# A change to a kernel

A Trainium2 kernel in raw Bass. Each change is traced through the code before it is run; then its result is given, and at the end why.

## The inputs

From the reference program:

~~~python
kernel_name = 'mk_adaln_d1_jaxref_r8_2db6c0'
_drawn_inputs = setup_inputs
def setup_inputs(seed: int=0):
    np.random.seed(seed)
    _w = jnp.asarray
    def _L0_attn_setup():
        import jax, jax.numpy as jnp
        import numpy as np
        BH = 32
        BW = 32
        key = jax.random.key(seed)
        k1, k2, k3, k4 = jax.random.split(key, 4)
        B, S, K, N = (2, 256, 512, 512)
        data = jax.random.normal(k1, (B, S, K), dtype=jnp.float32)
        weight = jax.random.normal(k2, (N, K), dtype=jnp.float32) * 0.02
        bias = jax.random.normal(k3, (N,), dtype=jnp.float32) * 0.02
        Nb, Kb = (N // BH, K // BW)
        block_on = jax.random.uniform(k4, (Nb, Kb)) < 0.3
        mask = jnp.repeat(jnp.repeat(block_on, BH, axis=0), BW, axis=1).astype(jnp.int32)
        return {'data': data, 'mask': mask, 'weight': weight, 'bias': bias}
    _L0_attn_in = _L0_attn_setup()
    def _L0_ffn_setup():
        import jax, jax.numpy as jnp
        import numpy as np
        DIM = 512
        HID = 1376
        R = 16
        SCALING = 32.0 / 16.0
        def _lora_linear(x, w, a, b):
            base = jnp.einsum('bsd,od->bso', x, w)
            low = jnp.einsum('bsr,or->bso', jnp.einsum('bsd,rd->bsr', x, a), b)
            return base + low * SCALING
        key = jax.random.key(seed)
        ks = jax.random.split(key, 10)
        s_in = 1.0 / np.sqrt(DIM)
        s_hid = 1.0 / np.sqrt(HID)
        return {'x': jax.random.normal(ks[0], (4, 256, DIM), jnp.float32), 'w1': jax.random.normal(ks[1], (HID, DIM), jnp.float32) * s_in, 'w3': jax.random.normal(ks[2], (HID, DIM), jnp.float32) * s_in, 'w2': jax.random.normal(ks[3], (DIM, HID), jnp.float32) * s_hid, 'lora_A1': jax.random.normal(ks[4], (R, DIM), jnp.float32) * s_in, 'lora_B1': jax.random.normal(ks[5], (HID, R), jnp.float32) * 0.02, 'lora_A3': jax.random.normal(ks[6], (R, DIM), jnp.float32) * s_in, 'lora_B3': jax.random.normal(ks[7], (HID, R), jnp.float32) * 0.02, 'lora_A2': jax.random.normal(ks[8], (R, HID), jnp.float32) * s_hid, 'lora_B2': jax.random.normal(ks[9], (DIM, R), jnp.float32) * 0.02}
    _L0_ffn_in = _L0_ffn_setup()
    _L0_c = _w((lambda *s: np.random.randn(*s).astype(np.float32) * 0.05)(2, 512))
    _L0_wmod = _w((lambda *s: np.random.randn(*s).astype(np.float32) * 0.05)(512, 6 * 512) * 512 ** (-0.5))
    _d = {'L0_attn_data': _L0_attn_in['data'], 'L0_attn_mask': _L0_attn_in['mask'], 'L0_attn_weight': _L0_attn_in['weight'], 'L0_attn_bias': _L0_attn_in['bias'], 'L0_ffn_w1': _L0_ffn_in['w1'], 'L0_ffn_w3': _L0_ffn_in['w3'], 'L0_ffn_w2': _L0_ffn_in['w2'], 'L0_ffn_lora_A1': _L0_ffn_in['lora_A1'], 'L0_ffn_lora_B1': _L0_ffn_in['lora_B1'], 'L0_ffn_lora_A3': _L0_ffn_in['lora_A3'], 'L0_ffn_lora_B3': _L0_ffn_in['lora_B3'], 'L0_ffn_lora_A2': _L0_ffn_in['lora_A2'], 'L0_ffn_lora_B2': _L0_ffn_in['lora_B2'], 'L0_c': _L0_c, 'L0_wmod': _L0_wmod}
    _x0 = _d['L0_attn_data']
    _d['L0_attn_data'] = jax.random.normal(jax.random.fold_in(jax.random.key(seed), 1), (2, 512, 512), dtype=_x0.dtype)
    del _x0
    return _d
def setup_inputs(seed=0):
    import zlib
    import numpy as np
    out = dict(_drawn_inputs(seed))
    spreads = {}
    factors = {'L0_attn_bias': 8.0}
    for name, (base, spread) in spreads.items():
        noise = np.random.default_rng([zlib.crc32(name.encode()), seed]).standard_normal(out[name].shape)
        drawn = base * np.exp(spread * noise) if base else spread * noise
        out[name] = jnp.asarray(drawn.astype(out[name].dtype))
    for name, factor in factors.items():
        out[name] = (out[name] * factor).astype(out[name].dtype)
    return out
~~~

## The kernel

This version passes the check below. Parts that the changes do not touch are left out, as marked.

~~~python
from contextlib import ExitStack
import numpy as np
import concourse.bass as bass
from concourse import mybir
P = 128
ALU = mybir.AluOpType
ACT = mybir.ActivationFunctionType
AX = mybir.AxisListType
F32 = mybir.dt.float32
F32R = mybir.dt.float32r
I32 = mybir.dt.int32
B, S, D, HID, R = 2, 512, 512, 1376, 16
# ... lines 13 to 16 left out
KT = D // P
T = S // P
TILES = B * T
NORMS = 2 * TILES
HT = -(-HID // P)
WIDTH = [min(P, HID - j * P) for j in range(HT)]
NB = D // BLOCK
HALF = D // 2
SLOTS = 4
# ... lines 26 to 28 left out
QUAD = 32
SHIFT_A, SCALE_A, GATE_A, SHIFT_F, SCALE_F, GATE_F = range(6)
# ... lines 31 to 36 left out
LORA_CUTS = [(LORA_B13, LORA_B13 + 2 * P), (LORA_A13, LORA_A2 + P), (LORA_B2, LORA_B13),
             (LORA_B13 + 2 * P, LORA_A13), (LORA_A2 + P, LORA_COLS)]
LORA_A = (1, 4)
# ... lines 40 to 56 stand in the diff
            jobs.append(("turn", STEP_TURN[s]))
    return jobs
SIDE_JOBS = side_jobs()
SIDE = {job: n for n, job in enumerate(SIDE_JOBS)}
def build(nc, x, mask, weight, bias, ffn, lora, c, wmod_a, wmod, identity, consts, out):
    x_rows = x.rearrange("(b p t) d -> b p t d", b=B, p=P)
    out_rows = out.rearrange("b (p t) d -> b p t d", p=P)
    wmod_rows = wmod.rearrange("(k p) n -> p k n", p=P)
    with ExitStack() as ctx:
        def sb(name, shape, dt=F32, at=ctx):
            return at.enter_context(nc.sbuf_tensor(name, shape, dt))
        def sem(name):
            return ctx.enter_context(nc.semaphore(name))
        xt = sb("xt", [P, B, T, D])
        ht_hi = [sb(f"ht_hi{b}", [P, KT, S], F32R) for b in range(B)]
        ht_lo = [sb(f"ht_lo{b}", [P, KT, S], F32R) for b in range(B)]
        work = sb("work", [P, T, D])
# ... lines 74 to 78 left out
        gates_f = sb("gates_f", [P, HALF])
        parts = sb("parts", [P, LORA_COLS], F32R)
        b13 = sb("b13", [P, 2, P], F32R)
        shift = sb("shift", [P, 2, KT, B])
        one_plus = sb("one_plus", [P, 2, KT, B])
        stats = sb("stats", [P, 2, 6])
# ... lines 85 to 91 stand in the diff
                up_hi.append(sb(f"w13_hi{j}", [P, KT, 2, WIDTH[j]], F32R, at))
                up_lo.append(sb(f"w13_lo{j}", [P, KT, 2, WIDTH[j]], F32R, at))
                down_hi.append(sb(f"w2_hi{j}", [P, D], F32R, at))
# ... lines 95 to 97 left out
        with ExitStack() as early:
            mask_sb = sb("mask_sb", [P, KT, D], I32, at=early)
            wa = sb("wa", [P, KT, D], at=early)
            mask_part = sb("mask_part", [P, KT * NB], at=early)
            block_on = sb("block_on", [P, KT * NB], at=early)
            ct = sb("ct", [P, KT, B], at=early)
            silu_c = sb("silu_c", [P, KT, 2, QUAD], at=early)
            bias_raw = sb("bias_raw", [QUAD + 1, D], at=early)
            mod_rows = sb("mod_rows", [P, HALF], at=early)
            gates_a = sb("gates_a", [P, HALF], at=early)
# ... lines 108 to 114 left out
            const = sb("const", [P, CONST_COLS], at=early)
            lora_raw = sb("lora_raw", [P, LORA_RAW], at=early)
            ident = sb("ident", [P, P], at=early)
        weight_tiles(range(EARLY_TILES, HT), ctx)
        mid = [wa[:, t] for t in range(T)]
        gate_row_a = [mask_sb[:, b].bitcast(F32) for b in range(B)]
        acc = [ctx.enter_context(nc.psum_tensor(f"acc{t}", [P, D], F32)) for t in range(T)]
        up_a = ctx.enter_context(nc.psum_tensor("up_a", [P, S], F32))
        up_b = ctx.enter_context(nc.psum_tensor("up_b", [P, S], F32))
        side = [ctx.enter_context(nc.psum_tensor(f"side{n}", [P, 512], F32)) for n in range(2)]
        c_loaded = sem("c_loaded")
        const_loaded = sem("const_loaded")
        ident_loaded = sem("ident_loaded")
        bias_loaded = sem("bias_loaded")
        x_loaded = [[sem(f"x_loaded{b}_{t}") for t in range(T)] for b in range(B)]
# ... lines 130 to 132 left out
        wmod_ga_loaded = sem("wmod_ga_loaded")
        wmod_f_loaded = sem("wmod_f_loaded")
        wmod_gf_loaded = sem("wmod_gf_loaded")
# ... lines 136 to 144 left out
        half_on_ready = sem("half_on_ready")
        parts_high_ready = sem("parts_high_ready")
        parts_ready = sem("parts_ready")
        mask_summed = sem("mask_summed")
        mask_out = sem("mask_out")
        block_on_ready = sem("block_on_ready")
# ... lines 151 to 154 left out
        col_a_ready = sem("col_a_ready")
        mod_out = sem("mod_out")
        mod_rows_ready = sem("mod_rows_ready")
        cols_out = sem("cols_out")
        cols_ready = sem("cols_ready")
        gate_out = sem("gate_out")
# ... lines 161 to 166 stand in the diff
        exponent_ready = sem("exponent_ready")
        variance_ready = sem("variance_ready")
        rstd_ready = sem("rstd_ready")
        centre_ready = sem("centre_ready")
        normed = sem("normed")
        normed_by_act = sem("normed_by_act")
        turned = sem("turned")
        h_ready = sem("h_ready")
# ... lines 175 to 178 left out
        attn_gated = sem("attn_gated")
        x1_by_pool = sem("x1_by_pool")
        x1_by_dve = sem("x1_by_dve")
        b13_ready = sem("b13_ready")
        merge_out = sem("merge_out")
        merged = sem("merged")
# ... lines 185 to 199 left out
        def weight_parts(r):
            j, n = divmod(r, 3)
            if n < 2:
                half = slice(n * KT // 2, (n + 1) * KT // 2)
                src = raw[:, r % SLOTS, 0:KT * WIDTH[j]].rearrange("p (k m n) -> p k m n", k=KT // 2, m=2)
                return src, up_hi[j][:, half], up_lo[j][:, half]
            return raw[0:WIDTH[j], r % SLOTS], down_hi[j][0:WIDTH[j]], down_lo[j][0:WIDTH[j]]
        def lora_place(n):
# ... lines 208 to 218 stand in the diff
        def x1_done(n):
            by_pool = sum(m in X1_POOL for m in range(n + 1))
            return (x1_by_pool, by_pool) if n in X1_POOL else (x1_by_dve, n + 1 - by_pool)
        def x2_done(n):
# ... lines 223 to 229 stand in the diff
                row = (2 * b + half) * QUAD
                queue.dma_start(dst[:, half * HALF:(half + 1) * HALF],
                                (gates_a, gates_f)[n][row:row + 1].unsqueeze(1).broadcast_to([1, P, HALF])
                                ).then_inc(gate_row_loaded[n][b], 16)
        block = ctx.enter_context(nc.Block())
        @block.sync
        def _(sp):
            def load_x(b):
                for t in range(T):
                    sp.dma_start(xt[:, b, t], x_rows[b, :, t]).then_inc(x_loaded[b][t], 16)
# ... lines 240 to 242 left out
            def load_lora(n):
                lo, hi = LORA_CUTS[n]
                if n == LORA_EARLY:
                    sp.wait_ge(parts_ready, LORA_EARLY)
                sp.dma_start(lora_place(n), lora[:, lo:hi]).then_inc(lora_loaded[n], 16)
            def load_mod(lo, hi, loaded):
                sp.dma_start(wmod_sb[:, :, (lo - GATE_A) * D:(hi - GATE_A) * D], wmod_rows[:, :, lo * D:hi * D]
                             ).then_inc(loaded, 16)
            load_x(0)
            for k in range(KT):
                sp.dma_start(wmod_a_sb[:, k], wmod_a[k]).then_inc(wmod_a_loaded[k], 16)
# ... lines 254 to 262 stand in the diff
                    load_lora(2)
                elif r == 4:
                    for n in range(LORA_EARLY, len(LORA_CUTS)):
# ... lines 266 to 269 left out
            for b in range(B):
                sp.wait_ge(*((down_gated, T) if b else (gates_ready, 2)))
                load_gates(sp, 1, b)
            for n in range(TILES):
                sp.wait_ge(*x2_done(n))
                sp.dma_start(out_rows[n // T, :, n % T], xt[:, n // T, n % T]).then_inc(stored, 16)
            sp.wait_ge(stored, 16 * TILES)
        @block.gpsimd
        def _(pool):
            nc.gpsimd.memset(silu_c[:], 0.0).then_inc(silu_c_cleared, 1)
# ... lines 280 to 282 left out
            def root(n, count):
# ... lines 284 to 288 left out
                nc.gpsimd.tensor_tensor(rstd[:, at], rstd[:, at], exponent[:, 0:count], ALU.pow
                                        ).then_inc(rstd_ready, count)
            def low(q):
                i, k = divmod(q, KT)
                b, _ = PASSES[i]
                pool.wait_ge(high_ready, q + 1)
                if q < CHUNKS:
                    pool.wait_ge(h_ready, q + 1)
                    src, tile = hbuf[:, q % 2], (slice(None), k)
                else:
                    src = work[:, k].rearrange("p (k s) -> p k s", k=KT)
                    tile = (slice(None), slice(None), slice(k * P, (k + 1) * P))
                nc.gpsimd.tensor_tensor(ht_lo[b][tile], src, f32(ht_hi[b][tile]), ALU.subtract
                                        ).then_inc(low_by_pool, 1)
            def spread(j):
                w = WIDTH[j]
                pool.wait_ge(parts_ready, 1 if j < 2 else len(LORA_CUTS))
                pool.wait_ge(half_on_ready, 1)
                if j:
                    pool.wait_ge(merge_out, 3 * (j - 1) + 2)
                for n in range(2):
                    nc.gpsimd.tensor_scalar(b13[:, n, 0:w],
                                            f32(parts[:, LORA_B13 + j * P:LORA_B13 + j * P + w]),
                                            half_on[:, n:n + 1], None, ALU.mult).then_inc(b13_ready, 1)
            def add_x1(n):
                b, t = divmod(n, T)
                pool.wait_ge(attn_gated, n + 1)
                nc.gpsimd.tensor_tensor(xt[:, b, t], mid[n % T], xt[:, b, t], ALU.add).then_inc(x1_by_pool, 1)
            def add_x2(n):
                b, t = divmod(n, T)
                pool.wait_ge(down_gated, n + 1)
                nc.gpsimd.tensor_tensor(xt[:, b, t], work[:, t], xt[:, b, t], ALU.add).then_inc(x2_by_pool, 1)
# ... lines 321 to 323 left out
            pool.wait_ge(rstd_ready, 2)
            pool.wait_ge(bias_high_ready, 2)
            nc.gpsimd.tensor_tensor(bias_parts[QUAD:QUAD + 1], bias_raw[QUAD:QUAD + 1],
# ... lines 327 to 353 stand in the diff
            spread(6)
            low(13)
            spread(7)
            low(14)
            spread(8)
            low(15)
            spread(9)
            spread(10)
# ... lines 362 to 365 left out
        def _(act):
            act.dma_start(ident[:], identity).then_inc(ident_loaded, 16)
            act.dma_start(ct[:], c).then_inc(c_loaded, 16)
            act.dma_start(const[:], consts).then_inc(const_loaded, 16)
            for row in range(2):
                act.dma_start(bias_raw[row * QUAD:row * QUAD + 1], bias[row:row + 1]).then_inc(bias_loaded, 16)
            act.wait_ge(c_loaded, 16)
            act.wait_ge(silu_c_cleared, 1)
            nc.scalar.activation(silu_c[:, :, 0, 0:B], ct[:], ACT.Silu).then_inc(silu_c_ready, 1)
            nc.scalar.activation(silu_c[:, :, 1, 0:1], ct[:, :, 1:2], ACT.Silu).then_inc(silu_c_ready, 1)
            act.wait_ge(bias_loaded, 32)
            act.wait_ge(bias_cleared, 1)
            for row in range(2):
                at = slice(row * QUAD, row * QUAD + 1)
# ... lines 380 to 391 stand in the diff
                return shift[:, second, k, b:b + 1], one_plus[:, second, k, b:b + 1]
            def high(q):
                i, k = divmod(q, KT)
                b, second = PASSES[i]
                act.wait_ge(turned, q + 1)
                if second:
                    act.wait_ge(cols_ready, 1)
                    act.wait_ge(attn_out, T * (b + 1))
                else:
                    act.wait_ge(col_a_ready, k + 1)
                bias_col, scale = columns_of(q)
                nc.scalar.activation(ht_hi[b][:, k], turn_bank(q)[:], ACT.Identity, bias=bias_col, scale=scale
                                     ).then_inc(high_ready, 1)
            def whole(q):
                act.wait_ge(high_ready, q + 1)
                if q >= 2:
                    act.wait_ge(*low_done(q - 2))
                bias_col, scale = columns_of(q)
                nc.scalar.activation(hbuf[:, q % 2], turn_bank(q)[:], ACT.Identity, bias=bias_col, scale=scale
                                     ).then_inc(h_ready, 1)
            def modulate_tile(t):
                b, second = PASSES[3]
                act.wait_ge(turned, CHUNKS + t + 1)
                act.wait_ge(cols_ready, 1)
                src = side[SIDE[("turn", t)] % 2]
                for k in range(KT):
                    last = nc.scalar.activation(
                        work[:, t, k * P:(k + 1) * P], src[:, k * P:(k + 1) * P], ACT.Identity,
                        bias=shift[:, second, k, b:b + 1], scale=one_plus[:, second, k, b:b + 1])
                last.then_inc(h_ready, 1)
                act.wait_ge(h_ready, CHUNKS + t + 1)
                act.wait_ge(attn_out, TILES)
                nc.scalar.activation(ht_hi[b][:, :, t * P:(t + 1) * P], work[:, t].rearrange("p (k s) -> p k s", k=KT),
                                     ACT.Copy).then_inc(high_ready, 1)
            def weight_high(r):
                act.wait_ge(merged, r + 1)
                src, dst, _ = weight_parts(r)
                nc.scalar.activation(dst, src, ACT.Copy).then_inc(w_high_ready, 1)
            def gate_abs(n):
                act.wait_ge(gate_out, n + 1)
                if n:
                    act.wait_ge(gates_ready, 1)
                nc.scalar.activation(g[:, 0:HALF], gate_bank(n)[:, 0:HALF], ACT.Abs, scale=2.0
                                     ).then_inc(gate_abs_ready, 1)
            def lora_high(n):
                lo, hi = LORA_CUTS[n]
                act.wait_ge(lora_loaded[n], 16)
                nc.scalar.activation(parts[:, lo:hi], lora_place(n), ACT.Copy).then_inc(parts_high_ready, 1)
# ... lines 440 to 445 stand in the diff
            high(1)
            masked_weight_high(1)
            whole(1)
            masked_weight_high(2)
            high(2)
# ... lines 451 to 478 stand in the diff
                more = s + 1 < HT
                act.wait_ge(h1_out, s + 1)
                if s:
                    act.wait_ge(g_low_ready, s)
                else:
                    act.wait_ge(gates_ready, 2)
                nc.scalar.activation(g[0:w], up_a[0:w], ACT.Silu).then_inc(silu_ready, 1)
                if s == 0:
                    for n in range(LORA_EARLY, len(LORA_CUTS)):
                        lora_high(n)
# ... lines 489 to 492 left out
                nc.scalar.activation(g_hi[s % 2][0:w], g[0:w], ACT.Copy).then_inc(g_high_ready, 1)
# ... lines 494 to 498 left out
        def _(dve):
            nc.vector.memset(f32(ht_lo[1][:, 0]), 1.0).then_inc(warm_ready, 1)
            def moment(n):
                i, t = divmod(n, T)
# ... lines 503 to 509 left out
                nc.vector.bn_stats(stats[:, n % 2], xt[:, b, t]).then_inc(stats_ready, 1)
                dve.wait_ge(stats_ready, n + 1)
                nc.vector.bn_aggr(moments[:, n], stats[:, n % 2]).then_inc(moments_ready, 1)
            def norm(n):
                i, t = divmod(n, T)
                b, _ = PASSES[i]
                dve.wait_ge(rstd_ready, n + 1)
                if i:
# ... lines 518 to 527 stand in the diff
                dve.wait_ge(high_ready, q + 1)
                dve.wait_ge(h_ready, q + 1)
                nc.vector.tensor_tensor(ht_lo[b][:, k], hbuf[:, q % 2], f32(ht_hi[b][:, k]), ALU.subtract
                                        ).then_inc(low_by_dve, 1)
            def columns_a(k):
                dve.wait_ge(col_a_out, k + 1)
                at = k * 2 * B
                nc.vector.tensor_copy(shift[:, 0, k], up_b[:, at:at + B])
                nc.vector.tensor_scalar(one_plus[:, 0, k], up_b[:, at + B:at + 2 * B], 1.0, None, ALU.add
# ... lines 537 to 543 stand in the diff
            def mask_sum(k):
                dve.wait_ge(mask_loaded[k], 16)
# ... lines 546 to 548 left out
            def mask_weight(k):
                blocks = slice(k * NB, (k + 1) * NB)
                dve.wait_ge(mask_out, k + 1)
                nc.vector.tensor_scalar(block_on[:, blocks], up_a[:, blocks], 0.0, None, ALU.is_gt
                                        ).then_inc(block_on_ready, 1)
                dve.wait_ge(block_on_ready, k + 1)
                dve.wait_ge(wa_loaded[k], 16)
                tile = wa[:, k].rearrange("p (n c) -> p n c", c=BLOCK)
                nc.vector.tensor_tensor(tile, tile, block_on[:, blocks].unsqueeze(2).broadcast_to([P, NB, BLOCK]),
                                        ALU.mult).then_inc(wa_masked, 1)
# ... lines 559 to 561 left out
            def gates_of(n):
                dst = (gates_a, gates_f)[n]
                dve.wait_ge(gate_abs_ready, n + 1)
                nc.vector.tensor_scalar(dst[:], gate_bank(n)[:, 0:HALF], 0.0, -0.5, ALU.is_ge, ALU.add
                                        ).then_inc(gate_sign_ready, 1)
                dve.wait_ge(gate_sign_ready, n + 1)
                nc.vector.scalar_tensor_tensor(dst[:], g[:, 0:HALF], 2 * GATE_MIN, dst[:], ALU.max, ALU.mult
                                               ).then_inc(gates_ready, 1)
            def lora_part(n):
                lo, hi = LORA_CUTS[n]
                keep = KEEP_A if n in LORA_A else KEEP_B
                dve.wait_ge(parts_high_ready, n + 1)
                nc.vector.scalar_tensor_tensor(parts[:, lo:hi], f32(parts[:, lo:hi]), const[:, keep:keep + 1],
                                               lora_place(n), ALU.mult, ALU.add).then_inc(parts_ready, 1)
# ... lines 576 to 582 stand in the diff
            def add_x1(n):
                b, t = divmod(n, T)
                dve.wait_ge(attn_gated, n + 1)
                nc.vector.tensor_tensor(xt[:, b, t], mid[n % T], xt[:, b, t], ALU.add).then_inc(x1_by_dve, 1)
            def merge(r):
                src, _, _ = weight_parts(r)
                rows = WIDTH[r // 3] if r % 3 == 2 else P
                cols = D if r % 3 == 2 else KT * WIDTH[r // 3]
                dve.wait_ge(raw_loaded[r % SLOTS], 16 * (r // SLOTS + 1))
                dve.wait_ge(merge_out, r + 1)
                w = raw[0:rows, r % SLOTS, 0:cols]
                nc.vector.scalar_tensor_tensor(w, merge_bank(r)[0:rows, 0:cols], SCALING, w,
                                               ALU.mult, ALU.add).then_inc(merged, 1)
            def weight_low(r):
                src, high, low_part = weight_parts(r)
                dve.wait_ge(w_high_ready, r + 1)
                nc.vector.tensor_tensor(low_part, src, f32(high), ALU.subtract).then_inc(w_ready, 1)
            def down_end(n):
                b, t = divmod(n, T)
                dve.wait_ge(down_out, n + 1)
                dve.wait_ge(gate_row_loaded[1][b], 32)
                if b:
                    dve.wait_ge(*x2_done(n - T))
                nc.vector.tensor_tensor(work[:, t], acc[t][:], gate_row[:], ALU.mult).then_inc(down_gated, 1)
                if n in X2_POOL:
# ... lines 608 to 613 stand in the diff
            moment(3)
# ... lines 615 to 622 stand in the diff
            masked_weight_low(0)
            columns_a(1)
            mask_weight(1)
            low(0)
# ... lines 627 to 632 left out
            columns_a(3)
            mask_weight(3)
# ... lines 635 to 665 stand in the diff
            for s in range(B * HT):
                w = WIDTH[s % HT]
# ... lines 668 to 670 left out
                if s == 1:
                    for n in range(LORA_EARLY, len(LORA_CUTS)):
                        lora_part(n)
                if more:
                    merge(3 * (s + 1))
                    merge(3 * (s + 1) + 1)
# ... lines 677 to 680 left out
                nc.vector.tensor_tensor(g[0:w], up_b[0:w], g[0:w], ALU.mult).then_inc(g_ready, 1)
# ... lines 682 to 689 left out
                if s in (1, 2):
                    n = 3 * T + 2 * (s - 1)
                    norm(n)
                    norm(n + 1)
# ... lines 694 to 698 left out
        @block.tensor
        def _(pe):
# ... lines 701 to 732 stand in the diff
            def mod_column(k):
                pe.wait_ge(wmod_a_loaded[k], 16)
                if k:
                    pe.wait_ge(col_a_ready, k)
                for v in range(2):
                    at = (2 * k + v) * B
                    for i in range(KT):
                        last = nc.tensor.matmul(up_b[:, at:at + B], wmod_a_sb[:, k, i, v], silu_c[:, i, 0, 0:B],
                                                start=(i == 0), stop=(i == KT - 1))
# ... lines 742 to 766 stand in the diff
                if k:
                    pe.wait_ge(block_on_ready, k)
                nc.tensor.matmul(up_a[:, blocks], const[:, BLOCK_ONES:BLOCK_ONES + P], mask_part[:, blocks],
# ... lines 770 to 775 left out
            def attend(b, k, m):
                if m == 0:
                    pe.wait_ge(high_ready, KT * b + k + 1)
                    if b == 0:
                        pe.wait_ge(wa_high_ready, k + 1)
                elif m == 1:
                    if b == 0:
                        pe.wait_ge(wa_ready, k + 1)
                else:
                    pe.wait_ge(*low_done(KT * b + k))
                h, w = ((ht_hi, wa_hi), (ht_hi, wa_lo), (ht_lo, wa_hi))[m]
                for t in range(T):
                    nc.tensor.matmul(acc[t][:], h[b][:, k, t * P:(t + 1) * P], w[k][:], start=False, stop=False)
            def attend_last(b):
                k = KT - 1
                pe.wait_ge(high_ready, KT * (b + 1))
                if b == 0:
                    pe.wait_ge(wa_ready, KT)
                pe.wait_ge(*low_done(KT * b + k))
                for t in range(T):
                    tile = slice(t * P, (t + 1) * P)
                    nc.tensor.matmul(acc[t][:], ht_hi[b][:, k, tile], wa_hi[k][:], start=False, stop=False)
                    nc.tensor.matmul(acc[t][:], ht_hi[b][:, k, tile], wa_lo[k][:], start=False, stop=False)
                    nc.tensor.matmul(acc[t][:], ht_lo[b][:, k, tile], wa_hi[k][:], start=False, stop=True
                                     ).then_inc(attn_out, 1)
            def merge(r):
# ... lines 802 to 810 stand in the diff
                if n < 2:
                    pe.wait_ge(b13_ready, 2 * (j + 1))
                    for k in range(KT // 2):
                        at = LORA_A13 + (n * KT // 2 + k) * P
                        last = nc.tensor.matmul(dst[:, k * 2 * w:(k + 1) * 2 * w], parts[:, at:at + P],
                                                b13[:, :, 0:w], start=True, stop=True)
                else:
                    at, b2 = LORA_A2 + (j // 2) * P, LORA_B2 + j % 2 * D
                    last = nc.tensor.matmul(dst[0:w], parts[:, at:at + w], parts[:, b2:b2 + D], start=True, stop=True)
                last.then_inc(merge_out, 1)
            def up(s, n, dst, signal):
                b, j = divmod(s, HT)
                w = WIDTH[j]
                pe.wait_ge(w_high_ready, 3 * j + 2)
                for m, (w_part, h) in enumerate([(up_hi, ht_hi), (up_lo, ht_hi), (up_hi, ht_lo)]):
                    if m == 1:
                        pe.wait_ge(w_ready, 3 * j + 2)
                    for k in range(KT):
# ... lines 829 to 832 left out
                        last = nc.tensor.matmul(dst[0:w], w_part[j][:, k, n], h[b][:, k],
                                                start=(m == 0 and k == 0), stop=(m == 2 and k == KT - 1))
                last.then_inc(signal, 1)
            def down(s, t):
# ... lines 837 to 845 left out
                last = nc.tensor.matmul(acc[t][:], lo, down_hi[j][0:w], start=False, stop=(j == HT - 1))
                if j == HT - 1:
                    last.then_inc(down_out, 1)
# ... lines 849 to 853 left out
            pe.wait_ge(const_loaded, 16)
# ... lines 855 to 859 left out
            turn(0)
            turn(1)
            mod_column(1)
            mask_blocks(1)
            attend(0, 0, 0)
            attend(0, 0, 1)
            mod_column(2)
            mask_blocks(2)
            attend(0, 0, 2)
            turn(2)
            attend(0, 1, 0)
            attend(0, 1, 1)
            mod_column(3)
# ... lines 873 to 908 stand in the diff
                more = s + 1 < HT
                if s == HT:
                    pe.wait_ge(high_ready, CHUNKS + T)
                    pe.wait_ge(low_by_pool, CHUNKS + T - len(LOW_DVE))
                pe.wait_ge(*((silu_ready, s) if s else (h_ready, CHUNKS - 1)))
                up(s, 0, up_a, h1_out)
                if more and s != 1:
                    merge(3 * (s + 1))
                    merge(3 * (s + 1) + 1)
                pe.wait_ge(*((g_ready, s) if s else (h_ready, CHUNKS)))
                up(s, 1, up_b, h3_out)
                if s == 1:
                    pe.wait_ge(parts_ready, len(LORA_CUTS))
                    merge(3 * (s + 1))
                    merge(3 * (s + 1) + 1)
# ... lines 924 to 932 left out
def launch_inputs(x, mask, weight, bias, w1, w3, w2, a1, b1, a3, b3, a2, b2, c, wmod):
# ... lines 934 to 943 left out
    for n, (a, b) in enumerate(((a1, b1), (a3, b3))):
        rows = slice(n * RANKS, (n + 1) * RANKS)
# ... lines 946 to 949 left out
        at = LORA_A2 + (j // 2) * P
        lora[(j % 2) * RANKS:(j % 2 + 1) * RANKS, at:at + w] = stack(a2[:, j * P:j * P + w])
    p = np.arange(P)
    consts = np.zeros((P, CONST_COLS), np.float32)
    consts[:, BLOCK_ONES:BLOCK_ONES + P] = p[:, None] // BLOCK == p // BLOCK
    consts[:, KEEP_B] = -(p // (2 * R) % 2)
# ... lines 956 to 961 stand in the diff
        "weight": by_feature(weight.T),
        "bias": np.tile(bias, (2, 1)),
# ... lines 964 to 969 left out
        "consts": consts,
# ... lines 971 to 988 left out
~~~

## The check

Each version is built for the chip and then run in the instruction-level simulator with its race detector on. The run must end, and the outputs must be finite and agree with the reference within bounds. A version can fail by a data race, a semaphore race, a deadlock, NaN or inf, wrong values, a read of memory that it has not written, or a refusal by the build. The simulator fills memory that was never written with NaN and refuses most reads of bytes that still belong to an earlier tile. The race detector takes semaphore waits and drains, with what follows from them, as order. Queue order serves between TensorE's matmuls and transposes, except in the row-tile case below; on another engine it does not order a compute instruction's write after an earlier compute instruction's read, whatever the distance. It also counts as data races, when nothing orders them, two engines on one PSUM bank and 32-partition quadrant, reads included; two matmuls from different row tiles of one tiling mode into one bank and quadrant; and two Pool instructions in which different Q7 cores both read or both write the same 16 partitions, the cores being counted from each operand's start partition. A wait on an engine's compute instruction covers its earlier compute instructions. Most reads of SBUF or PSUM bytes last written under another tensor's name are refused, padding included.

## Change 1, to the kernel above

~~~diff
--- before.py
+++ after.py
@@ -40,17 +40,18 @@
 LORA_RAW = sum(hi - lo for lo, hi in LORA_CUTS[0:LORA_EARLY])
 BLOCK_ONES, KEEP_B, KEEP_A = 0, P, P + 1
 HALF_ON = P + 2
-CONST_COLS = P + 4
+SELECT = P + 4
+CONST_COLS = P + 6
 PASSES = [(0, 0), (1, 0), (0, 1), (1, 1)]
 CHUNKS = 12
 LOW_DVE = (0, 8, 9, 10, 11)
-X1_POOL = (1, 3, 4, 5, 6, 7)
+X1_POOL = (0, 1, 4, 5, 6, 7)
 X2_POOL = (0, 1, 2, T, T + 2)
 STEP_TURN = {3: 0, 4: 1, 5: 2, 6: 3}
 MERGES = [("merge", r) for r in range(3 * HT)]
 FIRST_MERGES = 2
 def side_jobs():
-    jobs = [("gate", 1), MERGES[2]]
+    jobs = [MERGES[2]]
     for s in range(HT):
         jobs += MERGES[3 * (s + 1):3 * (s + 2)]
         if s in STEP_TURN:
@@ -85,7 +86,7 @@
         moments = sb("moments", [P, NORMS, 2])
         rstd = sb("rstd", [P, NORMS])
         exponent = sb("exponent", [P, T])
-        centre = sb("centre", [P, T])
+        centre = sb("centre", [P, 2 * T])
         half_on = sb("half_on", [P, 2])
         def weight_tiles(js, at):
             for j in js:
@@ -161,6 +162,8 @@
         gate_abs_ready = sem("gate_abs_ready")
         gate_sign_ready = sem("gate_sign_ready")
         gates_ready = sem("gates_ready")
+        gate_spread = sem("gate_spread")
+        gate_copied = sem("gate_copied")
         gate_row_loaded = [[sem(f"gate_row_loaded{n}_{b}") for b in range(B)] for n in range(2)]
         stats_ready = sem("stats_ready")
         moments_ready = sem("moments_ready")
@@ -208,11 +211,9 @@
             start = sum(hi - lo for lo, hi in LORA_CUTS[n // LORA_EARLY * LORA_EARLY:n])
             return lora_raw[:, start:start + LORA_CUTS[n][1] - LORA_CUTS[n][0]]
         def turn_bank(q):
-            return side[q % 2] if q < 2 * KT else (up_a, up_b)[q % 2]
+            return (up_a, up_b)[q % 2] if 2 * KT <= q < 2 * KT + 2 else side[q % 2]
         def merge_bank(r):
-            return (up_a, up_b)[r] if r < FIRST_MERGES else side[SIDE[("merge", r)] % 2]
-        def norm_done(i, t):
-            return (normed_by_act, t + 1) if i == 1 else (normed, T * (i - (i > 1)) + t + 1)
+            return (up_b, up_a)[r] if r < FIRST_MERGES else side[SIDE[("merge", r)] % 2]
         def low_done(q):
             by_dve = sum(n in LOW_DVE for n in range(q + 1))
             return (low_by_dve, by_dve) if q in LOW_DVE else (low_by_pool, q + 1 - by_dve)
@@ -223,7 +224,7 @@
             by_pool = sum(m in X2_POOL for m in range(n + 1))
             return (x2_by_pool, by_pool) if n in X2_POOL else (x2_by_dve, n + 1 - by_pool)
         def gate_bank(n):
-            return side[SIDE[("gate", 1)] % 2] if n else up_b
+            return (up_b, up_a)[n]
         def load_gates(queue, n, b):
             dst = gate_row if n else gate_row_a[b]
             for half in range(2):
@@ -254,9 +255,9 @@
                 load_attention(k)
             load_mod(GATE_A, SHIFT_F, wmod_ga_loaded)
             load_x(1)
-            load_mod(SHIFT_F, GATE_F, wmod_f_loaded)
             load_lora(0)
             load_lora(1)
+            load_mod(SHIFT_F, GATE_F, wmod_f_loaded)
             for r in range(3 * HT):
                 if r == 2:
                     load_mod(GATE_F, GATE_F + 1, wmod_gf_loaded)
@@ -327,27 +328,28 @@
                                     f32(bias_parts[QUAD:QUAD + 1]), ALU.subtract).then_inc(bias_ready, 1)
             pool.wait_ge(bias_ready, 1)
             root(2, 2)
-            for q in range(1, KT):
-                low(q)
+            low(1)
+            low(2)
             root(T, 2)
+            low(3)
             root(T + 2, 2)
+            spread(0)
+            add_x1(0)
+            add_x1(1)
             low(KT)
             low(KT + 1)
-            add_x1(1)
-            add_x1(3)
-            low(KT + 2)
             root(2 * T, 2)
             root(2 * T + 2, 2)
+            low(KT + 2)
             low(KT + 3)
-            spread(0)
+            spread(1)
             for n in range(T, TILES):
                 if n in X1_POOL:
                     add_x1(n)
-            spread(1)
             spread(2)
+            spread(3)
             root(3 * T, 2)
             root(3 * T + 2, 2)
-            spread(3)
             spread(4)
             spread(5)
             low(12)
@@ -380,12 +382,14 @@
                 nc.scalar.activation(bias_parts[at], bias_raw[at], ACT.Copy).then_inc(bias_high_ready, 1)
             def mod_evacuate():
                 act.wait_ge(mod_out, 1)
-                nc.scalar.activation(mod_rows[:], up_b[:, 0:HALF], ACT.Copy).then_inc(mod_rows_ready, 1)
-            def norm(t):
-                act.wait_ge(centre_ready, 1)
-                act.wait_ge(turned, KT)
-                nc.scalar.activation(work[:, t], xt[:, 1, t], ACT.Identity, bias=centre[:, t:t + 1],
-                                     scale=rstd[:, T + t:T + t + 1]).then_inc(normed_by_act, 1)
+                nc.scalar.activation(mod_rows[:], up_a[:, 0:HALF], ACT.Copy).then_inc(mod_rows_ready, 1)
+            def norm(n):
+                i, t = divmod(n, T)
+                act.wait_ge(centre_ready, n - 1)
+                if i:
+                    act.wait_ge(turned, KT)
+                nc.scalar.activation(work[:, t], xt[:, i, t], ACT.Identity, bias=centre[:, n:n + 1],
+                                     scale=rstd[:, n:n + 1]).then_inc(normed_by_act, 1)
             def columns_of(q):
                 i, k = divmod(q, KT)
                 b, second = PASSES[i]
@@ -440,6 +444,8 @@
             def masked_weight_high(k):
                 act.wait_ge(wa_masked, k + 1)
                 nc.scalar.activation(wa_hi[k][:], wa[:, k], ACT.Copy).then_inc(wa_high_ready, 1)
+            norm(2)
+            norm(3)
             high(0)
             masked_weight_high(0)
             whole(0)
@@ -451,28 +457,38 @@
             whole(2)
             masked_weight_high(3)
             high(3)
+            gate_abs(0)
             whole(3)
-            gate_abs(0)
-            for b in range(B):
-                act.wait_ge(gates_ready, 1)
-                load_gates(act, 0, b)
             lora_high(0)
             lora_high(1)
-            for t in range(T):
-                norm(t)
-            for q in range(KT, 2 * KT):
-                high(q)
-                whole(q)
-                if q == KT + 1:
-                    mod_evacuate()
-                elif q == KT + 2:
-                    lora_high(2)
+            norm(T)
+            norm(T + 1)
+            act.wait_ge(gate_spread, 1)
+            nc.scalar.activation(gate_row_a[0], up_b[:], ACT.Copy).then_inc(gate_copied, 1)
+            norm(T + 2)
+            norm(T + 3)
+            load_gates(act, 0, 1)
+            high(4)
+            whole(4)
+            high(5)
+            mod_evacuate()
+            whole(5)
+            high(6)
+            whole(6)
+            gate_abs(1)
+            high(7)
+            whole(7)
             weight_high(0)
             weight_high(1)
-            gate_abs(1)
-            for q in range(2 * KT, 3 * KT):
-                high(q)
-                whole(q)
+            high(8)
+            high(9)
+            whole(8)
+            high(10)
+            high(11)
+            whole(9)
+            whole(10)
+            whole(11)
+            lora_high(2)
             weight_high(2)
             for s in range(B * HT):
                 w = WIDTH[s % HT]
@@ -518,10 +534,11 @@
                     dve.wait_ge(turned, KT * i)
                 nc.vector.tensor_scalar(work[:, t], xt[:, b, t], moments[:, n, 0:1], rstd[:, n:n + 1],
                                         ALU.subtract, ALU.mult).then_inc(normed, 1)
-            def centres():
-                dve.wait_ge(rstd_ready, 2 * T)
-                nc.vector.scalar_tensor_tensor(centre[:], moments[:, T:2 * T, 0], -1.0, rstd[:, T:2 * T],
-                                               ALU.mult, ALU.mult).then_inc(centre_ready, 1)
+            def centres(n):
+                dve.wait_ge(rstd_ready, n + 2)
+                at = slice(n, n + 2)
+                nc.vector.scalar_tensor_tensor(centre[:, at], moments[:, at, 0], -1.0, rstd[:, at],
+                                               ALU.mult, ALU.mult).then_inc(centre_ready, 2)
             def low(q):
                 i, k = divmod(q, KT)
                 b, _ = PASSES[i]
@@ -537,7 +554,7 @@
                                         ).then_inc(col_a_ready, 1)
             def columns_f():
                 dve.wait_ge(cols_out, 1)
-                src = up_b[:, 0:HALF].rearrange("p (c v h b) -> p v h c b", c=2, v=2, h=2)
+                src = up_a[:, 0:HALF].rearrange("p (c v h b) -> p v h c b", c=2, v=2, h=2)
                 nc.vector.tensor_copy(shift[:, 1].rearrange("p (h c) b -> p h c b", h=2), src[:, 0, :, :, 0:B])
                 nc.vector.tensor_scalar(one_plus[:, 1].rearrange("p (h c) b -> p h c b", h=2), src[:, 1, :, :, 0:B],
                                         1.0, None, ALU.add).then_inc(cols_ready, 1)
@@ -576,7 +593,10 @@
             def attn_gate(n):
                 b, t = divmod(n, T)
                 dve.wait_ge(attn_out, n + 1)
-                dve.wait_ge(gate_row_loaded[0][b], 32)
+                if b:
+                    dve.wait_ge(gate_row_loaded[0][b], 32)
+                else:
+                    dve.wait_ge(gate_copied, 1)
                 if b:
                     dve.wait_ge(*x1_done(n - T))
                 nc.vector.tensor_tensor(mid[n % T], acc[t][:], gate_row_a[b], ALU.mult).then_inc(attn_gated, 1)
@@ -608,6 +628,8 @@
                     return
                 dve.wait_ge(down_gated, n + 1)
                 nc.vector.tensor_tensor(xt[:, b, t], work[:, t], xt[:, b, t], ALU.add).then_inc(x2_by_dve, 1)
+            dve.wait_ge(const_loaded, 16)
+            nc.vector.tensor_copy(half_on[:], const[:, HALF_ON:HALF_ON + 2]).then_inc(half_on_ready, 1)
             moment(0)
             moment(1)
             moment(2)
@@ -615,8 +637,7 @@
             norm(0)
             norm(1)
             mask_sum(0)
-            norm(2)
-            norm(3)
+            centres(2)
             columns_a(0)
             mask_weight(0)
             mask_sum(1)
@@ -635,31 +656,30 @@
             moment(4)
             moment(5)
             masked_weight_low(3)
+            centres(4)
             gates_of(0)
             moment(6)
             moment(7)
-            dve.wait_ge(const_loaded, 16)
-            nc.vector.tensor_copy(half_on[:], const[:, HALF_ON:HALF_ON + 2]).then_inc(half_on_ready, 1)
-            centres()
+            centres(6)
             lora_part(0)
             lora_part(1)
             for n in range(T):
                 attn_gate(n)
-            add_x1(0)
             add_x1(2)
+            add_x1(3)
+            columns_f()
             for n in range(2 * T, 3 * T):
                 moment(n)
-            columns_f()
+            gates_of(1)
+            merge(0)
+            merge(1)
             for n in range(2 * T, 3 * T):
                 norm(n)
-            lora_part(2)
-            merge(0)
-            merge(1)
             weight_low(0)
             weight_low(1)
-            gates_of(1)
             for q in range(2 * KT, 3 * KT):
                 low(q)
+            lora_part(2)
             merge(2)
             for n in range(T, 2 * T):
                 attn_gate(n)
@@ -701,32 +721,30 @@
             def free_side(job):
                 n = SIDE[job]
                 if n < 2:
-                    pe.wait_ge(h_ready, 2 * KT - 1 + n)
+                    pe.wait_ge(h_ready, CHUNKS - 1 + n)
                 else:
                     kind, index = SIDE_JOBS[n - 2]
-                    if kind == "gate":
-                        pe.wait_ge(gates_ready, index + 1)
-                    elif kind == "turn":
+                    if kind == "turn":
                         pe.wait_ge(h_ready, CHUNKS + index + 1)
                     else:
                         pe.wait_ge(merged, index + 1)
                 return side[n % 2]
             def turn(q):
                 i, k = divmod(q, KT)
-                pe.wait_ge(*norm_done(i, T - 1))
+                pe.wait_ge(normed_by_act, min(2 + T * i, 2 + T))
+                if i != 1:
+                    pe.wait_ge(normed, 2 + T * (i - 1) if i else 2)
                 if q == 2 * KT:
-                    pe.wait_ge(merged, 1)
-                elif q == 2 * KT + 1:
                     pe.wait_ge(merged, FIRST_MERGES)
-                elif q >= 2:
-                    pe.wait_ge(h_ready, q - 1)
+                elif q >= 2 and q != 2 * KT + 1:
+                    pe.wait_ge(h_ready, q - 1 if q < 2 * KT else q - 3)
                 dst = turn_bank(q)
                 for t in range(T):
                     last = nc.tensor.transpose(dst[:, t * P:(t + 1) * P], work[:, t, k * P:(k + 1) * P], ident[:])
                 last.then_inc(turned, 1)
             def turn_tile(t):
                 dst = free_side(("turn", t))
-                pe.wait_ge(*norm_done(3, t))
+                pe.wait_ge(normed, 2 + T + t + 1)
                 for k in range(KT):
                     last = nc.tensor.transpose(dst[:, k * P:(k + 1) * P], work[:, t, k * P:(k + 1) * P], ident[:])
                 last.then_inc(turned, 1)
@@ -742,25 +760,39 @@
                 last.then_inc(col_a_out, 1)
             def mod_rows_f():
                 pe.wait_ge(wmod_f_loaded, 16)
+                pe.wait_ge(block_on_ready, KT)
                 for k in range(KT):
                     for q in range(4):
                         at = ((SHIFT_F, SCALE_F)[q // 2] - GATE_A) * D + q % 2 * HALF
-                        last = nc.tensor.matmul(up_b[q * QUAD:(q + 1) * QUAD, 0:HALF], silu_c[:, k, 0],
+                        last = nc.tensor.matmul(up_a[q * QUAD:(q + 1) * QUAD, 0:HALF], silu_c[:, k, 0],
                                                 wmod_sb[:, k, at:at + HALF], start=(k == 0), stop=(k == KT - 1))
                 last.then_inc(mod_out, 1)
             def columns_f():
                 pe.wait_ge(mod_rows_ready, 1)
                 for c in range(2):
-                    last = nc.tensor.transpose(up_b[:, c * P:(c + 1) * P], mod_rows[:, c * P:(c + 1) * P], ident[:])
+                    last = nc.tensor.transpose(up_a[:, c * P:(c + 1) * P], mod_rows[:, c * P:(c + 1) * P], ident[:])
                 last.then_inc(cols_out, 1)
-            def gate_rows(n, dst):
+            def gate_rows(n):
                 vector = GATE_F if n else GATE_A
+                if n:
+                    pe.wait_ge(wmod_gf_loaded, 16)
+                    pe.wait_ge(cols_ready, 1)
+                else:
+                    pe.wait_ge(wmod_ga_loaded, 16)
+                    pe.wait_ge(col_a_ready, KT)
                 for k in range(KT):
                     for q in range(4):
                         at = (vector - GATE_A) * D + q % 2 * HALF
-                        last = nc.tensor.matmul(dst[q * QUAD:(q + 1) * QUAD, 0:HALF], silu_c[:, k, q // 2],
+                        last = nc.tensor.matmul(gate_bank(n)[q * QUAD:(q + 1) * QUAD, 0:HALF], silu_c[:, k, q // 2],
                                                 wmod_sb[:, k, at:at + HALF], start=(k == 0), stop=(k == KT - 1))
                 last.then_inc(gate_out, 1)
+            def spread_gate():
+                pe.wait_ge(gates_ready, 1)
+                for half in range(2):
+                    last = nc.tensor.matmul(up_b[:, half * HALF:(half + 1) * HALF],
+                                            const[:, SELECT + half:SELECT + half + 1].broadcast_to([P, P]),
+                                            gates_a[:], start=True, stop=True)
+                last.then_inc(gate_spread, 1)
             def mask_blocks(k):
                 blocks = slice(k * NB, (k + 1) * NB)
                 pe.wait_ge(mask_summed, k + 1)
@@ -802,9 +834,9 @@
                 j, n = divmod(r, 3)
                 w = WIDTH[j]
                 if r == 0:
-                    pe.wait_ge(block_on_ready, KT)
+                    pe.wait_ge(gate_copied, 1)
                 elif r == 1:
-                    pe.wait_ge(cols_ready, 1)
+                    pe.wait_ge(gates_ready, 2)
                 else:
                     free_side(("merge", r))
                 dst = merge_bank(r)
@@ -873,36 +905,33 @@
             mask_blocks(3)
             attend(0, 1, 2)
             turn(3)
-            pe.wait_ge(col_a_ready, KT)
-            pe.wait_ge(wmod_ga_loaded, 16)
-            gate_rows(0, up_b)
+            gate_rows(0)
             for m in range(3):
                 attend(0, 2, m)
             attend_last(0)
+            spread_gate()
+            mod_rows_f()
             turn(4)
             turn(5)
-            pe.wait_ge(gates_ready, 1)
-            mod_rows_f()
             attend_bias(1)
             for m in range(3):
                 attend(1, 0, m)
+            columns_f()
             turn(6)
-            columns_f()
             for m in range(3):
                 attend(1, 1, m)
+            gate_rows(1)
             turn(7)
+            for m in range(3):
+                attend(1, 2, m)
             pe.wait_ge(parts_ready, 2)
             merge(0)
-            for m in range(3):
-                attend(1, 2, m)
             merge(1)
-            attend_last(1)
-            pe.wait_ge(wmod_gf_loaded, 16)
-            gate_rows(1, free_side(("gate", 1)))
             turn(8)
             turn(9)
             turn(10)
             turn(11)
+            attend_last(1)
             pe.wait_ge(parts_ready, LORA_EARLY)
             merge(2)
             for s in range(B * HT):
@@ -956,6 +985,7 @@
     consts[:, KEEP_A] = -(p // R % 2)
     for n in range(2):
         consts[:, HALF_ON + n] = p // RANKS == n
+        consts[n * QUAD, SELECT + n] = 1.0
     return {
         "x": x.reshape(B * S, D),
         "mask": by_feature(mask.T),
~~~

### Trace

1. Hunks in order.
- Constants: `SELECT`; `CONST_COLS` 132→134; `X1_POOL` swaps 3 for 0; `side_jobs` drops the gate job.
- `centre` becomes [P, 8]; semaphores `gate_spread` and `gate_copied` are new.
- `turn_bank`: q 0–7 and 10–11 on `side`, 8 on `up_a`, 9 on `up_b`. `merge_bank`: r0 `up_b`, r1 `up_a`. `gate_bank`: 0 `up_b`, 1 `up_a`. `norm_done` goes.
- SP: the `wmod_f` load follows lora 0 and 1.
- Pool: roots, lows, spreads and `add_x1` are reordered.
- ACT: norms 2–7, the copy to `gate_row_a[0]`, new order.
- DVE: `centres(n)` in pairs, `half_on` first, `gates_of(1)` and `lora_part(2)` moved.
- PE: waits in `free_side` and `turn`, `mod_rows_f`/`columns_f` on `up_a`, `spread_gate`, `attend_last(1)` later.
- Host: `consts[n * QUAD, SELECT + n] = 1.0`.

2. Norm counts. DVE now does norms 0, 1, 8–11 and 12–15; ACT does 2–7. `turn(0)` needs `normed_by_act` 2 and `normed` 2. `turn(4)` needs `min(2+4, 6)` = 6 on ACT. `turn(8)` needs 6 and `normed` 2+4 = 6. `turn_tile(0)` needs 7, which is norm 12. Together the counts cover the last tile that each transpose reads.

3. Centres. `centres(2)`, `(4)`, `(6)` raise `centre_ready` to 2, 4, 6. ACT asks n-1: norm 2 asks 1, norm 3 asks 2, norm 4 asks 3, norm 7 asks 6. Does ACT see x loaded? `centres(n)` follows the matching moments on DVE and waits `rstd_ready` n+2; a wait on an engine's compute instruction covers its earlier compute instructions, here the moments, which waited for `x_loaded`. Overwriting `work` in norms 4–7 is held by `act.wait_ge(turned, KT)`.

4. Could the start deadlock? ACT norm 2 needs `centres(2)`, which needs `rstd_ready` 4 from `root(2, 2)`. Pool first needs `bias_high_ready` 2, and ACT issues those copies before `norm(2)`. DVE has only `norm(0)`, `norm(1)` and `mask_sum(0)` between the moments and `centres(2)`. `centres(4)` needs `root(T, 2)` after `low(2)`, hence `whole(2)`, which ACT reaches without it. `centres(6)` needs `low(3)`, hence `whole(3)`, after `gate_abs(0)`; PE reaches `gate_rows(0)` after `turn(3)`, which asks only `h_ready` 2. No cycle.

5. `spread_gate`. Operands: `const[:, SELECT+half]` repeated 128 times as stationary, `gates_a` as moving, both fp32 in SBUF; output 256 columns of `up_b`. Every output row m is `gates_a[half*32]`: row 0 for half 0, row 32 for half 1, the same rows `load_gates` uses for b=0 (`(2*b+half)*QUAD`). Are the other rows finite? `gate_rows` writes all four quadrants, `silu_c` is cleared, and `gates_of` writes `dst[:]`, so zeros multiply finite values. The two `start=True` matmuls use disjoint columns; the Trainium skill's PSUM page says `first_mm` clears bits, not data, so the second leaves half 0 intact.

6. Is `up_b` free then? ACT's Abs read precedes `gate_abs_ready`, DVE's read precedes `gate_sign_ready`, and both precede `gates_ready` 1. ACT copies after `gate_spread`; the next writer, `merge(0)`, has `pe.wait_ge(gate_copied, 1)`. `gate_rows(0)` itself waits `col_a_ready` 4.

7. The copy's destination is `mask_sb[:, 0]` viewed as F32, the same tensor. Its last printed consumers, the mask sums, lie on DVE before `gates_ready`. The removed ACT wait `gates_ready` 1 before `load_gates` is replaced through `gate_spread`, since PE waited for `gates_ready`. DVE's b=0 gating waits `gate_copied`; b=1 still receives its two DMAs, 32.

8. `up_a` chain: mask blocks are read by DVE; `mod_rows_f` waits `block_on_ready` KT. ACT evacuates; `columns_f` waits `mod_rows_ready`. DVE reads; `gate_rows(1)` waits `cols_ready`. ACT and DVE read; `merge(1)` waits `gates_ready` 2. `turn(8)` waits `merged` 2, which also frees `up_b` for `turn(9)`. `up(0, 0)` waits `h_ready` 11, beyond `whole(8)`; `up(0, 1)` waits 12, beyond `whole(9)`. No gap.

9. `side` banks. `turn(10)` waits 10-3 = 7, so `whole(6)` has read `side[0]`; `turn(11)` waits 8, `whole(7)`. `MERGES[2]` is job 0 on `side[0]` and waits `h_ready` 11 = `whole(10)`; merge 3 is job 1 and waits 12. Merge 4, job 2, waits `merged` 3. ACT and DVE find banks through the same `SIDE`, so parity moves together.

10. Middle deadlock check. PE `turn(4)` needs ACT norm 7, behind the copy, behind `spread_gate`, which PE issued earlier; that needs `low(3)`, ahead of Pool's `add_x1`. Pool's `add_x1(0)` needs `attn_gated` 1, from DVE after `lora_part(1)` and `gate_copied`; ACT's `lora_high(0)` and `(1)` precede the copy. `whole(6)` needs `low(4)`, after `add_x1(1)`, ahead of `root(8)`. `root(8)` needs moments 8–9, after DVE `columns_f`, which needs PE `columns_f`, after `attend(1, 0)` and before `turn(6)`. `attend(1, 1, 2)` needs `low(5)`, before `root(8)`. `gates_of(1)` needs `gate_abs(1)` after `whole(6)`, fed by `gate_rows(1)`. `low(6)` then proceeds, `attend(1, 2)`, `merge(0)` and `merge(1)` follow, so `weight_high(0)` and DVE `norm(8)` are free.

11. Later. ACT's `whole(10)` needs DVE `low(8)`, which needs `high_ready` 9 and `h_ready` 9, both earlier on ACT. `lora_part(2)` follows `low(11)`; `lora_high(2)` follows `whole(11)`; PE wants it only at `merge(2)`. `attend_last(1)` comes before `merge(2)`, hence before DVE's gates 4–7. SP blocks on `parts_ready` only from r=4, and DVE's merges by then need raw 0–2.

12. `spread(3)` now precedes `root(12)`. Does that close a loop? It needs `merge_out` 8, PE `merge(7)` at s=1, which needs `b13_ready` 6 (`spread(2)`) and `g_ready` 1. DVE reaches `norm(12)` only after its own `merge(7)` in s=1. `spread(1)` needs `merge_out` 2, independent of the later adds. No loop; the moments 12–15 lie in unprinted lines.

13. x1 counts: Pool 0, 1 → 1, 2; DVE 2, 3 → 1, 2; Pool 4 → 3. DVE issues `add_x1(2)` and `add_x1(3)`, Pool the rest. `xt` reads by ACT norms 2 and 3 precede the adds through `turned` and `attn_out`.

14. Space grows by 16 and 8 bytes per partition, small. `half_on` waits `const_loaded`.

15. Forecast: no fault is found. The riskiest new access is `spread_gate` overwriting `up_b` and ACT reading it; `pe.wait_ge(gates_ready, 1)` and `pe.wait_ge(gate_copied, 1)` close it. Residual doubt lies in unprinted waits and the repeated stationary operand. A pass is expected.

Verdict before the run: it passes the check (chance of passing: 85 in 100).

### Result

The version passed the check.

## Why change 1 passed

A near version failed with a data race:

~~~text
RaceCondition: Single-core race (core 0)
READ(wa) without proper synchronization with prior op WRITE(wa) which is DVE instruction #55, but this READ is only synchronized with DVE instructions through #53.
Prior Instruction I-781 : DVE TensorTensor wait:S[gate_copied]>=1 out=[dt.float32@wa_set:[[2048, 128], [1, 512]]] in=[dt.float32@acc0_set:[[512, 128], [1, 512]], dt.float32@mask_sb_set:[[2048, 128], [1, 512]]] op=AluOpType.mult  update:S[attn_gated]++1
[cut]
~~~

From that version to this one (the hunks that bear on the fault; 7 others are left out):

~~~diff
--- before.py
+++ after.py
@@ -664,20 +664,18 @@
             lora_part(0)
             lora_part(1)
-            attn_gate(1)
-            attn_gate(3)
-            attn_gate(0)
-            add_x1(0)
-            attn_gate(2)
+            for n in range(T):
+                attn_gate(n)
             add_x1(2)
+            add_x1(3)
+            columns_f()
+            for n in range(2 * T, 3 * T):
+                moment(n)
+            gates_of(1)
             merge(0)
             merge(1)
             for n in range(2 * T, 3 * T):
-                moment(n)
-            columns_f()
+                norm(n)
             weight_low(0)
             weight_low(1)
-            gates_of(1)
-            for n in range(2 * T, 3 * T):
-                norm(n)
             for q in range(2 * KT, 3 * KT):
                 low(q)
~~~

The easiest break is the pairing of `attn_gated` with its readers. `add_x1(n)` waits `attn_gated` for n + 1, which covers gate n only if gate n is among the first n + 1 gates issued. The line that keeps this is `for n in range(T):` over `attn_gate(n)` on DVE, so count 1 is gate 0 and count 4 is gate 3.

The near version issued gates 1, 3, 0, then `add_x1(0)`. Its wait for 1 was met by `attn_gate(1)`, while `mid[0]`, a slice of `wa`, was written by the third gate.

The message fits: the write reads `acc0` and `mask_sb`, so it is `attn_gate(0)`, DVE #55. The read is ordered only through #53, which is `attn_gate(1)` if the three gates are consecutive. The reader is cut off; it is likely DVE's `add_x1(0)`, the next instruction.

The deciding rule is the counts in the code, plus the check's rule that, off TensorE, waits and drains, not queue order, order accesses. The Trainium skill's VectorE page agrees: two consecutive DVE instructions without a semaphore can give a stale read.

In the passing version `add_x1(0)` runs on Pool, and its wait for 1 is met by gate 0. `add_x1(2)` and `add_x1(3)` on DVE wait for 3 and 4.

On a chip. No chip run of this version is shown, and a pass in the simulator leaves that open.

The trace in hindsight. The forecast was right. Steps 10 and 13 came nearest to the deciding place: step 10 names `attn_gated` 1 for `add_x1(0)` and step 13 gives the `x1` counts correctly, but neither tests `attn_gated` against the order of the gates, the point that broke the near version.

One step is false. Step 4 says `turn(3)` "asks only `h_ready` 2"; it also waits `normed_by_act` 2 and `normed` 2. Its conclusion of no cycle stands.

The other counts recompute correctly, such as `merge_out` 8 being `merge(7)`. Step 7 on the mask sums, step 11 on the SP waits and step 12 on moments 12–15 rest partly on left-out lines. The pass settles in the simulator the doubts about unprinted waits and the repeated stationary operand.

To carry over. When a change reorders producers that share one counting semaphore, recheck that each consumer's count n + 1 is still reached only after its own producer, including a consumer on the same VectorE queue.
